# A change to a kernel

A Trainium2 kernel in raw Bass. Each change is traced through the code before it is run; then its result is given, and at the end why.

## The inputs

The reference program's inputs, by name, type and shape:

~~~text
x: float32 [8, 512, 1024]
ctx_512: float32 [8, 512, 256]
L0_ffn_select_weight: float32 [8, 1024, 8]
L0_ffn_select_mean_diff: float32 [8, 1024]
L0_ffn_imp_center: float32 [8]
L0_ffn_imp_slope: float32 [8]
L0_ffn_lora_update: float32 [8, 1024, 8]
L0_ffn_lora_degen: float32 [8, 1024, 8]
L0_ffn_bias_w: float32 [8, 1024]
L0_ffn_debias_w: float32 [8, 1024]
~~~

## The kernel

This version passes the check below. Parts that the changes do not touch are left out, as marked.

~~~python
import concourse.bass as bass
from concourse import mybir
from contextlib import ExitStack
def xattn_ffn(nc: bass.Bass, x, ctx_in, sel_w, sel_mu, imp_center, imp_slope, lora_up, lora_dn,
              bias_w, debias_w, out):
    f32, f16 = mybir.dt.float32, mybir.dt.float16
    ALU = mybir.AluOpType
    ACT = mybir.ActivationFunctionType
    AX = mybir.AxisListType
    P = 128
    B, S, E = x.shape
    CE = ctx_in.shape[2]
    D = 32
    KV = CE // D
    G = E // D // KV
    ST = S // P
    CB = CE // P
    NX, _, NS = sel_w.shape
    EC = E // P
    UNITS = B * KV
    TILES = B * ST
    EPS = 1e-5
    UP = 16.0
    EXP_SCALE = 1.0 / (UP * UP * D ** 0.5)
    SHIFT_UNIT = 4096.0
    NP3 = 3 * D
    STACK = NP3 + 1
    NE = NX * NS
    WC = 2 * NE + NX
    ONE_ROW = 96
    assert NE + NX <= ONE_ROW and G * D == P and S == 512 and NE + NX <= P
    q_scr = nc.dram_tensor("q_split", [B, 2, KV, P, S], f16, kind="Internal").ap()
    k_scr = nc.dram_tensor("k_split", [B, 2, CB, P, S], f16, kind="Internal").ap()
    o_scr = nc.dram_tensor("x_attended", [B, S, G, KV, D], f32, kind="Internal").ap()
    def wait(eng, sem, count):
        if not isinstance(count, int) or count > 0:
            eng.wait_ge(sem, count)
    with ExitStack() as keep:
        sem = lambda name: keep.enter_context(nc.semaphore(name))
        ident = keep.enter_context(nc.sbuf_tensor("ident", [P, P], f32))
        ones = keep.enter_context(nc.sbuf_tensor("ones", [P, P], f32))
        power = keep.enter_context(nc.sbuf_tensor("power", [P, 1], f32))
        consts_set, ident_set = sem("consts_set"), sem("ident_set")
        SLOTS = 4
        q_stack = keep.enter_context(nc.sbuf_tensor("q_stack", [STACK, SLOTS, G, S], f16))
        k_stack = keep.enter_context(nc.sbuf_tensor("k_stack", [STACK, SLOTS, S], f16))
        high_mem = keep.enter_context(nc.sbuf_tensor("high_mem", [P, SLOTS * S], f32))
        highs = high_mem[:].bitcast(f16).rearrange("p (k l s) -> p k l s", k=2, l=SLOTS)
        q_high, k_high = highs[:, 0], highs[:, 1]
        s_in = [sem(f"s_in{i}") for i in range(SLOTS)]
        m_in = [sem(f"m_in{i}") for i in range(SLOTS)]
        rows_set = sem("rows_set")
        def load_unit(sp, u):
# ... lines 54 to 61 stand in the diff
            for row, part in enumerate((0, 1, 0)):
                sp.dma_start(k_stack[row * D:(row + 1) * D, slot], k_scr[b, part, c, rows]).then_inc(s_in[slot], 16)
        GROUPS, EARLY = 4, 2
        xa_early = [keep.enter_context(nc.sbuf_tensor(f"xa{i}", [P, ST, E], f32)) for i in range(EARLY)]
        t_in = [sem(f"t_in{i}") for i in range(GROUPS * ST)]
        a_tiles = o_scr.rearrange("b (t p) g h d -> (b t) p (g h d)", p=P)
        kb = lambda name, shape: keep.enter_context(nc.sbuf_tensor(name, shape, f32))
        sel_sb = kb("sel_sb", [P, NX, EC, NS])
        upd_sb = kb("upd_sb", [P, NX, EC, NS])
        deg_sb = kb("deg_sb", [P, NX, EC, NS])
        deg_cols = kb("deg_cols", [P, EC, NE])
        mu_sb = kb("mu_sb", [P, NX, EC])
        deb_sb = kb("deb_sb", [P, NX, EC])
        w_all = kb("w_all", [P, EC, WC])
# ... lines 76 to 83 stand in the diff
        rank = kb("rank", [P, NX])
        w_in, b_in, zeroed, prep, folded = sem("w_in"), sem("b_in"), sem("zeroed"), sem("prep"), sem("folded")
        down_turned, down_copied, cst_done = sem("down_turned"), sem("down_copied"), sem("cst_done")
        with ExitStack() as own:
            sb = lambda name, shape, dt: own.enter_context(nc.sbuf_tensor(name, shape, dt))
            BANKS, SUMS = 3, 3
            row_max = sb("row_max", [P, 2, G * ST], f32)
            shift = sb("shift", [G * ST, 2, P], f16)
            v_in = sb("v_in", [P, 2, ST, D], f32)
            probs = sb("probs", [P, 2, ST, G, S], f32)
            sums = sb("sums", [P, SUMS, G, S], f32)
            den_t = sb("den_t", [P, S], f32)
            inv = sb("inv", [P, 2, S // D], f32)
            o_t = sb("o_t", [P, 2, S], f32)
            HALF = KV // 2
# ... lines 99 to 106 stand in the diff
            rstd = sb("rstd", [P, 2], f32)
            neg_mean = sb("neg_mean1", [P, 2], f32)
            psum = own.enter_context(nc.psum_tensor("psum", [P, 8, S], f32))
            s_ps, st_ps, o_ps = psum[:, 0:G], psum[:, G:G + BANKS], psum[:, G + BANKS]
            tail_mem = probs[:].rearrange("p s t g c -> p s (t g c)")
            as_tiles = lambda v: v.rearrange("p (t e) -> p t e", e=E)
            xa = xa_early + [as_tiles(tail_mem[:, s, 0:ST * E]) for s in range(2)]
            x_out = as_tiles(tail_mem[:, 1, ST * E:2 * ST * E])
            mixT = tail_mem[:, 0, ST * E:ST * E + ST * P].rearrange("p (t m) -> p t m", t=ST)
            y = as_tiles(prod_mem[:])
            yT = high_mem[:].rearrange("p (t c m) -> p t c m", t=2, m=P)
            stats3 = sb("stats3", [P, 2, 2, 6], f32)
# ... lines 119 to 124 left out
            rows = upd_sb[:].rearrange("p n c s -> p (n c s)")[:, 0:12 * ST * NX].rearrange(
                "p (j t n) -> p j t n", j=12, t=ST)
            y_sq = sb("y_sq", [P, 2, ST], f32)
            top = sb("top", [P, 2, ST], f32)
            z_e = sb("z_e", [P, ST, NX], f32)
            x_scale = sb("x_scale", [P, GROUPS, ST], f32)
            skip_part = sb("skip_part", [P, ST], f32)
            shift_in = [sem("shift_in0"), sem("shift_in1")]
            v_sem = [sem("v_in0"), sem("v_in1")]
            a_out = [sem("a_out0"), sem("a_out1")]
            xo_in, o_scaled = [sem("xo_in0"), sem("xo_in1")], sem("o_scaled")
            max_scored, reduced, max_turned = sem("max_scored"), sem("reduced"), sem("max_turned")
# ... lines 137 to 142 stand in the diff
            turned, high_done, low_done = sem("turned"), sem("high_done"), sem("low_done")
            split_out = sem("split_out")
            o_taken, den_taken, inv_made, o_made = sem("o_taken"), sem("den_taken"), sem("inv_made"), sem("o_made")
            t_out = [sem(f"t_out{i}") for i in range(ST)]
            ln_chain, gate_chain = sem("ln_chain"), sem("gate_chain")
            var_ready3, rstd_done3, y_done = sem("var_ready3"), sem("rstd_done3"), sem("y_done")
            y_turned, yT_done, z_done = sem("y_turned"), sem("yT_done"), sem("z_done")
            z_read, e_ready, e_done, mix_done = sem("z_read"), sem("e_ready"), sem("e_done"), sem("mix_done")
            mix_turned, mixT_done, r_done, final = sem("mix_turned"), sem("mixT_done"), sem("r_done"), sem("final")
            block = own.enter_context(nc.Block())
            NSC = ST * G
# ... lines 154 to 159 stand in the diff
            whole = lambda n: FIRST <= n < TILES
# ... lines 161 to 166 stand in the diff
                    scores = [("score", u, n) for n in range(BEGIN[u % 2][t], BEGIN[u % 2][t + 1])] if live(u) else []
                    half = MIDST[u % 2][t] - BEGIN[u % 2][t]
                    if u % 2 == 1 and t < PIECES and whole(tile_of(u)):
                        filled.append(("part", tile_of(u), t))
                    filled += scores[:half]
                    if t == 2 and live(u + 1):
                        filled.append(("max", u + 1, 0))
                    filled += scores[half:]
                    if t == (ST - 1 if u % 2 == 1 else 2) and live(u - 1):
# ... lines 176 to 191 left out
            pair = lambda first: psum[:, first:first + 2].rearrange("p a s -> p (a s)")
            r_ps = pair(G + BANKS - 1)
            LAST_R = 6
# ... lines 195 to 200 stand in the diff
            o_tiles = out.rearrange("b (t p) e -> (b t) p e", p=P)
            @block.gpsimd
            def _(pool):
# ... lines 204 to 210 left out
                def inverse_root(n):
                    k = n % 2
                    wait(pool, var_ready, n + 1)
                    wait(pool, xn_done, n - 1)
                    pool.tensor_tensor(rstd[:, k:k + 1], var_eps[:, k:k + 1], power[:], ALU.pow
                                       ).then_inc(rstd_done, 1)
# ... lines 217 to 223 stand in the diff
                pool.memset(mix[:], 0.0).then_inc(zeroed, 1)
                for n in range(NX):
                    pool.memset(rank[:, n:n + 1], float(NX - n)).then_inc(zeroed, 1)
# ... lines 227 to 234 stand in the diff
                    wait(pool, o_taken, u + 1)
                    turned_rows = o_t[:, u % 2].rearrange("p (a d) -> p a d", d=D)
                    pool.tensor_tensor(turned_rows, turned_rows,
                                       inv[:, u % 2].unsqueeze(2).to_broadcast([P, S // D, D]),
                                       ALU.mult).then_inc(o_scaled, 1)
                    wait(pool, xo_in[half], 16 * G * HALF * (u // KV + 1))
                    wait(pool, o_scaled, u + 1)
                    pool.tensor_tensor(o_all[:, half, :, h, :], o_all[:, half, :, h, :], turned_rows,
                                       ALU.add).then_inc(o_made, 1)
                def row_root(q, k, t):
# ... lines 245 to 252 left out
                    pool.tensor_scalar(neg_mr[:, k, t:t + 1], mv3[:, k, t, 0:1], rstd3[:, k, t:t + 1], -1.0,
                                       ALU.mult, ALU.mult).then_inc(rstd_done3, 1)
                for u in range(-AHEAD, UNITS + 2):
                    if u == UNITS + 1:
                        row_root(1, 1, 0)
                    if live(u - 1):
                        wait(pool, exped, NSC * u)
                        wait(pool, den_done, u - 1)
                        pool.tensor_tensor(sums[:, (2 * u - 1) % SUMS], probs[:, (u - 1) % 2, 2],
                                           probs[:, (u - 1) % 2, 3], ALU.add).then_inc(back_done, 1)
                    if live(u - 2):
                        normalise(u - 2)
                    if u % 2 == 1 and whole(tile_of(u) + 1):
                        inverse_root(tile_of(u) + 1)
# ... lines 267 to 269 left out
                    if live(u):
                        wait(pool, exped, NSC * u + NSC // 2)
                        wait(pool, den_done, u - 1)
                        pool.tensor_tensor(sums[:, 2 * u % SUMS], probs[:, u % 2, 0], probs[:, u % 2, 1],
                                           ALU.add).then_inc(front_done, 1)
                for n in range(ST + 1, TILES):
                    row_root(n // ST, n // ST % GROUPS, n % ST)
            @block.sync
# ... lines 278 to 294 stand in the diff
                                 shift[:, u % 2, :]).then_inc(shift_in[u % 2], 16)
                def load_v(u):
                    wait(sp, pv_done, ST * (u - 1))
                    sp.dma_start(v_in[:, u % 2], ctx_in[u // KV, :, u % KV * D:(u % KV + 1) * D]
                                 .rearrange("(t p) d -> p t d", p=P)).then_inc(v_sem[u % 2], 16)
                def store_half(u):
                    b, half = u // KV, u // HALF % 2
                    wait(sp, o_made, u + 1)
                    for g in range(G):
                        sp.dma_start(o_scr[b, :, g, half * HALF:(half + 1) * HALF, :]
                                     .rearrange("(a c) h d -> c a (h d)", c=D),
                                     o_all[g * D:(g + 1) * D, half].rearrange("c a h d -> c a (h d)")
                                     ).then_inc(a_out[half], 16)
                def load_addend(j, g):
                    b, half = j // 2, j % 2
                    wait(sp, a_out[half], 64 * b)
                    for h in range(HALF):
# ... lines 312 to 336 stand in the diff
                        store_split(n - 1)
# ... lines 338 to 346 stand in the diff
                        store_half(u - 3)
# ... lines 348 to 357 stand in the diff
                    if UNITS - KV <= u < UNITS:
                        n = u - (UNITS - KV)
                        sp.dma_start(xa_early[n // ST][:, n % ST, :], a_tiles[n]).then_inc(t_in[n], 16)
# ... lines 361 to 385 left out
                steps(sp, body)
                for t in range(ST):
                    sp.wait_ge(t_out[t], 16 * B)
# ... lines 389 to 396 stand in the diff
                        last = pe.matmul(s_ps[:, g, :], q_high[rows, u % SLOTS, t * P:(t + 1) * P],
                                         k_high[rows, u % SLOTS, :], start=True, stop=True)
                    last.then_inc(max_scored, 1)
                def bank_free(*use):
# ... lines 401 to 405 left out
                    if what == "den":
                        pe.wait_ge(den_taken, u + 1)
                    if what == "part":
# ... lines 409 to 421 stand in the diff
                    if begin == 0:
                        wait(pe, s_in[u % SLOTS], 96 * (u // SLOTS + 1))
                        wait(pe, shift_in[u % 2], 16 * (u // 2 + 1))
                    for n in range(begin, end):
                        t, g = n // G, n % G
                        bank_free("score", u, n)
                        for row in range(0, P, D):
                            last = pe.matmul(st_ps[row:row + D, bank_of["score", u, n], :],
                                             k_stack[:, u % SLOTS, t * P + row:t * P + row + D],
                                             q_stack[:, u % SLOTS, g, :], start=True, stop=True)
                        last.then_inc(scored, 1)
                def gather(u, t):
# ... lines 434 to 438 left out
                    wait(pe, exped, NSC * u + G * (t + 1))
                    for g in range(G):
                        last = pe.matmul(o_ps[g * D:(g + 1) * D, :], v_in[:, u % 2, t, :],
                                         probs[:, u % 2, t, g, :], start=(t == 0), stop=(t == ST - 1))
                    last.then_inc(pv_done, 1)
# ... lines 444 to 450 left out
                def last_denominators(u):
                    wait(pe, back_done, u + 1)
                    for g in range(G):
                        last = pe.matmul(st_ps[g * D:(g + 1) * D, bank_of["den", u, 0], :], ones[:, 0:D],
                                         sums[:, (2 * u + 1) % SUMS, g, :], start=False, stop=True)
                    last.then_inc(den_done, 1)
                def turn_max(u):
                    wait(pe, reduced, ST * (u + 1))
                    bank_free("max", u, 0)
                    pe.transpose(st_ps[0:G * ST, bank_of["max", u, 0], 0:P], row_max[:, u % 2, :], ident[:]).then_inc(max_turned, 1)
                def turn_down(half):
                    pe.wait_ge(prep, 1)
                    wait(pe, down_copied, half)
                    for i in range(4):
# ... lines 465 to 471 stand in the diff
                              ).then_inc(folded, 1)
                pe.wait_ge(consts_set, 3)
                for n in range(FIRST):
                    for i in range(PIECES):
                        turn_part(n, i)
                pe.wait_ge(rows_set, 1)
                for u in range(-AHEAD, UNITS + 2):
# ... lines 479 to 494 stand in the diff
                            if live(u - 1):
                                gather(u - 1, ST - 1)
                        elif live(u):
                            gather(u, t - 1)
                        if t == 2 and live(u + 1):
                            turn_max(u + 1)
                        if live(u):
                            score_keys(u, MIDST[u % 2][t], BEGIN[u % 2][t + 1])
                        if t == (ST - 1 if u % 2 == 1 else 2) and live(u - 1) and live(u):
                            first_denominators(u - 1)
                def turn(q, t):
# ... lines 506 to 510 left out
                    for c in range(EC):
                        last = pe.transpose(y_ps[:, t % 2, c, :], y[:, t % 2, c:E:EC], ident[:])
                    last.then_inc(y_turned, 1)
                def project(q, t):
# ... lines 515 to 521 left out
                    for c in range(EC):
                        last = pe.matmul(z_ps[:, t % 2, 0:WC], yT[:, t % 2, c, :], w_all[:, c, :],
                                         start=(c == 0), stop=(c == EC - 1))
                    last.then_inc(z_done, 1)
                def turn_mix(q):
# ... lines 527 to 531 left out
                    for t in range(ST):
                        last = pe.transpose(mix_ps[:, t, :], mix[:, t, :], ident[:])
                    last.then_inc(mix_turned, 1)
                def result(q, t):
                    n = ST * q + t
                    wait(pe, mixT_done, q + 1)
                    if n - 1 in SPREAD and n - 3 not in SPREAD:
                        wait(pe, yT_done, ST * B + n - (ST * B - LAST_R) - 2)
                    else:
                        wait(pe, final, previous(n) + 1)
                    for half in range(2):
                        last = pe.matmul(result_bank(n)[:, half * 512:(half + 1) * 512], mixT[:, t, :],
                                         down[:, half * 512:(half + 1) * 512], start=True, stop=True)
                    last.then_inc(r_done, 1)
# ... lines 546 to 581 left out
            def _(act):
                def copy_down(half):
                    act.wait_ge(down_turned, half + 1)
                    act.activation(down[0:NE, :].rearrange("m (p c) -> m c p", c=EC)[:, 4 * half:4 * half + 4, :],
                                   o_ps[0:NE].rearrange("m (c p) -> m c p", p=P), ACT.Copy
                                   ).then_inc(down_copied, 1)
                def copy_constants():
                    act.wait_ge(folded, 1)
                    act.activation(cst[:], o_ps[:, 0:WC + 2 * NX], ACT.Copy).then_inc(cst_done, 1)
                    act.wait_ge(cst_done, 1)
                    act.activation(neg_slope[:], cst[:, WC + NX:], ACT.Copy, scale=-1.0).then_inc(cst_done, 1)
                def make_shift(u):
                    wait(act, max_turned, u + 1)
                    wait(act, shift_in[u % 2], 16 * (u // 2))
                    act.activation(shift[:, u % 2, :], st_ps[0:G * ST, bank_of["max", u, 0], 0:P], ACT.Copy,
                                   scale=-1.0 / SHIFT_UNIT).then_inc(shift_made, 1)
# ... lines 598 to 604 stand in the diff
                    wait(act, rstd_done, n + 1)
                    act.activation(xn[:, n % 2], xn[:, n % 2], ACT.Copy, scale=rstd[:, n % 2:n % 2 + 1]
                                   ).then_inc(xn_done, 1)
# ... lines 608 to 634 stand in the diff
                                   xa[k][:, t, :].rearrange("p (g h d) -> p h g d", h=KV, g=G),
                                   ACT.Identity, scale=rstd3[:, k, t:t + 1], bias=neg_mr[:, k, t:t + 1]).then_inc(y_done, 1)
                for u in range(-AHEAD, UNITS):
                    tile = tile_of(u)
                    def centring_pass():
                        if u % 2 == 0 and whole(tile):
                            scale_centred(tile)
                        if u % 2 == 1 and whole(tile + 1):
                            centre(tile + 1)
# ... lines 644 to 652 stand in the diff
                        if live(u):
                            s = u % 2
                            for n in range(BEGIN[u % 2][t], BEGIN[u % 2][t + 1]):
                                keys, g = n // G, n % G
# ... lines 657 to 659 left out
                                if n == MIDST[u % 2][2] and live(u + 1):
# ... lines 661 to 664 left out
                                act.activation(probs[:, s, keys, g, :], st_ps[:, bank_of["score", u, n], :], ACT.Exp,
                                               scale=EXP_SCALE).then_inc(exped, 1)
# ... lines 667 to 708 left out
                        normalise(q + 1, after, 3)
                        copy_yT(q + 1, 2)
# ... lines 711 to 736 stand in the diff
                    wait(dve, max_scored, ST * u + t + 1)
                    dve.reduce_max(row_max[:, u % 2, t:G * ST:ST], s_ps[:], AX.X).then_inc(reduced, 1)
# ... lines 739 to 746 left out
                def invert(u):
                    wait(dve, den_taken, u + 1)
                    wait(dve, o_made, u - 1)
                    dve.reciprocal(inv[:, u % 2, :], den_t[:, 0:S:D]).then_inc(inv_made, 1)
                def moments(n):
# ... lines 752 to 761 stand in the diff
                    dve.bn_aggr(mv[:, n % 2], stats[:, n % 2]).then_inc(mv_done, 1)
                def guard(n):
                    k = n % 2
                    dve.wait_ge(mv_done, n + 1)
                    dve.tensor_scalar(neg_mean[:, k:k + 1], mv[:, k, 0:1], -1.0, None, ALU.mult)
                    dve.tensor_scalar_add(var_eps[:, k:k + 1], mv[:, k, 1:2], EPS).then_inc(var_ready, 1)
                def low_part(n, i):
                    cols = slice(n % 2 * P, (n % 2 + 1) * P)
# ... lines 770 to 784 stand in the diff
                    variance(n)
                    guard(n)
                statistics(0)
                for n in range(FIRST):
# ... lines 789 to 795 stand in the diff
                    n, s = ST * q + t, t % 2
                    wait(dve, t_in[ST * k + t], 16 * (q // GROUPS + 1))
                    dve.bn_stats(stats3[:, s, 0, :], xa[k][:, t, 0:512])
                    dve.bn_stats(stats3[:, s, 1, :], xa[k][:, t, 512:1024]).then_inc(ln_chain, 1)
                    dve.wait_ge(ln_chain, LN * n + 1)
# ... lines 801 to 808 stand in the diff
                            low_part(n, t)
                        if t == 0 and live(u - 2) and u % 2 == 0:
                            take_denominators(u - 2)
                        if t == 0 and live(u - 1):
# ... lines 813 to 826 stand in the diff
                        if u * ST + t in range(ST * UNITS - 6, ST * UNITS - 2):
                            row_moments(0, 0, u * ST + t - (ST * UNITS - 6))
                def read_z(q, pair):
                    n = ST * q + 2 * pair
                    wait(dve, mix_done, q)
                    wait(dve, z_done, n + 2)
                    dve.tensor_tensor(z_sb[:, 2 * pair:2 * pair + 2, :], z_ps[:, :, 0:WC],
                                      cst[:, 0:WC].unsqueeze(1).to_broadcast([P, 2, WC]), ALU.subtract
                                      ).then_inc(z_read, 1)
                row = lambda j: rows[:, j]
                over = lambda v: v.unsqueeze(1).to_broadcast([P, ST, NX])
# ... lines 838 to 862 left out
                def gates(q, k):
# ... lines 864 to 878 left out
                    dve.tensor_tensor(mix[:, :, 0:NE].rearrange("p t (n s) -> p t n s", n=NX),
                                      z_sb[:, :, NE:2 * NE].rearrange("p t (n s) -> p t n s", n=NX),
                                      mix[:, :, NE:NE + NX].unsqueeze(3).to_broadcast([P, ST, NX, NS]),
                                      ALU.mult).then_inc(mix_done, 1)
                    assert count[0] == GATE, count
                def finish(q, k, t):
# ... lines 885 to 891 left out
                    for g in range(G):
                        last = dve.scalar_tensor_tensor(out=by_head(x_out[:, t, :], g),
# ... lines 894 to 897 left out
                    last.then_inc(final, 1)
                def body(q, k, more, before):
                    following = more and not (isinstance(q, int) and q == B - 1)
                    after, last = (k + 1) % GROUPS, (k - 1) % GROUPS
# ... lines 902 to 949 left out
~~~

## The check

Each version is built for the chip and then run in the instruction-level simulator with its race detector on. The run must end, and the outputs must be finite and agree with the reference within bounds. A version can fail by a data race, a semaphore race, a deadlock, NaN or inf, wrong values, a read of memory that it has not written, or a refusal by the build. The simulator fills memory that was never written with NaN and refuses most reads of bytes that still belong to an earlier tile.

## Change 1, to the kernel above

~~~diff
--- before.py
+++ after.py
@@ -54,8 +54,9 @@
             b, h, slot = u // KV, u % KV, u % SLOTS
             c, rows = h * D // P, slice(h * D % P, h * D % P + D)
             high = k_scr[b, 0, c, rows]
-            sp.dma_start(q_high[:, slot], q_scr[b, 0, h]).then_inc(m_in[slot], 16)
-            sp.dma_start(k_high[:, slot], high.unsqueeze(0).to_broadcast([G, D, S])).then_inc(m_in[slot], 16)
+            if u > 0:
+                sp.dma_start(q_high[:, slot], q_scr[b, 0, h]).then_inc(m_in[slot], 16)
+                sp.dma_start(k_high[:, slot], high.unsqueeze(0).to_broadcast([G, D, S])).then_inc(m_in[slot], 16)
             by_group = lambda part: q_scr[b, part, h].rearrange("(g d) s -> d g s", d=D)
             for row, part in enumerate((0, 0, 1)):
                 sp.dma_start(q_stack[row * D:(row + 1) * D, slot], by_group(part)).then_inc(s_in[slot], 16)
@@ -76,8 +77,6 @@
         down = kb("down", [P, E])
         mix = kb("mix", [P, ST, P])
         prod_mem = kb("prod_mem", [P, 2 * KV * P])
-        prod = xa_early[0][:].rearrange("p t e -> p (t e)")[:, 0:3 * NX * NS * EC].rearrange(
-            "p (k n s c) -> p k n s c", k=3, n=NX, s=NS)
         c_part = kb("c_part", [P, WC + 2 * NX])
         cst = kb("cst", [P, WC + 2 * NX])
         neg_slope = kb("neg_slope", [P, NX])
@@ -99,8 +98,20 @@
             o_all = sb("o_all", [P, 2, S // D, HALF, D], f32)
             xin, xn = xa_early[EARLY - 1][:, 0:2], xa_early[EARLY - 1][:, 2:4]
             cin = sb("cin", [P, 2, CE], f32)
-            q_parts = prod_mem[:].bitcast(f16).rearrange("p (l h s) -> p l h s", l=2, h=KV)
-            k_parts = sb("k_parts", [P, 2, CB, 2 * P], f16)
+            first_use = probs[:, 1].rearrange("p t g s -> p (t g s)")
+            Q_PART, K_PART, PRODUCTS = KV * 2 * P, CB * 2 * P, 3 * NX * NS * EC
+            cin_early = first_use[:, Q_PART + K_PART:Q_PART + K_PART + ST * CE].rearrange("p (n e) -> p n e", e=CE)
+            prod = first_use[:, Q_PART + K_PART + ST * CE:Q_PART + K_PART + ST * CE + PRODUCTS].rearrange(
+                "p (k n s c) -> p k n s c", k=3, n=NX, s=NS)
+            q_main = prod_mem[:].bitcast(f16).rearrange("p (l h s) -> p l h s", l=2, h=KV)
+            k_main = sb("k_parts", [P, 2, CB, 2 * P], f16)
+            q_early = first_use[:, 0:Q_PART].bitcast(f16).rearrange("p (l h s) -> p l h s", l=2, h=KV)
+            k_early = first_use[:, Q_PART:Q_PART + K_PART].bitcast(f16).rearrange("p (l c s) -> p l c s", l=2, c=CB)
+            UPFRONT = 2 + ST
+            x_tile = lambda n: xa_early[0][:, n - 2] if 2 <= n < UPFRONT else xin[:, n % 2]
+            c_tile = lambda n: cin_early[:, n - 2] if 2 <= n < UPFRONT else cin[:, n % 2]
+            q_parts_of = lambda n: q_early if n // 2 == 1 else q_main
+            k_parts_of = lambda n: k_early if n // 2 == 1 else k_main
             stats = sb("stats", [P, 2, 2, 6], f32)
             mv = sb("mv", [P, 2, 2], f32)
             var_eps = sb("var_eps", [P, 2], f32)
@@ -137,6 +148,8 @@
             shift_made, scored, exped, pv_done = sem("shift_made"), sem("scored"), sem("exped"), sem("pv_done")
             front_done, back_done, den_done = sem("front_done"), sem("back_done"), sem("den_done")
             x_in = [sem("x_in0"), sem("x_in1")]
+            x_first = [sem(f"x_first{i}") for i in range(UPFRONT)]
+            first_in, early_out = sem("first_in"), sem("early_out")
             stats_done, mv_done, var_ready = sem("stats_done"), sem("mv_done"), sem("var_ready")
             rstd_done, xn_done = sem("rstd_done"), sem("xn_done")
             centred = sem("centred")
@@ -154,6 +167,7 @@
             AHEAD = 2
             LEAD = ST + ST // 2
             live = lambda u: 0 <= u < UNITS
+            stored = lambda pairs: 32 * (pairs - 1) if pairs > 1 else 32 * pairs
             maxima_at = lambda u, t: ((u * ST + t + LEAD) // ST, (t + LEAD) % ST)
             FIRST, PIECES = ST + 1, 3
             tile_of = lambda u: (u + AHEAD) // 2 + FIRST
@@ -161,6 +175,7 @@
             BEGIN = ((0, 4, 9, 13, NSC), (0, 4, 8, 12, NSC))
             MIDST = ((2, 6, 11, 15), (2, 6, 10, 14))
             CENTRE_AT = (13, NSC)
+            DOWN_AT, FOLD_AT = ((-AHEAD, ST - 1), (1 - AHEAD, 0)), (1 - AHEAD, ST - 1)
             filled = [("part", n, i) for n in range(FIRST) for i in range(PIECES)]
             for u in range(-AHEAD, UNITS + 2):
                 for t in range(ST):
@@ -195,6 +210,11 @@
             SPREAD = {ST * B - LAST_R + i: (r_ps, pair(0), pair(2))[i % 3] for i in range(LAST_R)}
             result_bank = lambda n: SPREAD.get(n, r_ps)
             previous = lambda n: n - 3 if n - 3 in SPREAD else n - 1
+            def x_landed(eng, n):
+                if n < UPFRONT:
+                    eng.wait_ge(x_first[n], 32)
+                else:
+                    eng.wait_ge(x_in[n % 2], 32 * ((n - UPFRONT) // 2 + 1))
             def steps(eng, body):
                 for q in range(B + 1):
                     body(q, q % GROUPS, q < B, q > 0)
@@ -217,7 +237,7 @@
                 pool.wait_ge(consts_set, 3)
                 pool.memset(k_stack[NP3:STACK], SHIFT_UNIT).then_inc(rows_set, 1)
                 pool.wait_ge(rows_set, 1)
-                for n in range(2):
+                for n in range(3):
                     inverse_root(n)
                 pool.memset(c_part[:], 0.0).then_inc(zeroed, 1)
                 pool.memset(down[:], 0.0).then_inc(zeroed, 1)
@@ -227,8 +247,31 @@
                 pool.wait_ge(zeroed, 3 + NX)
                 pool.memset(down[ONE_ROW:ONE_ROW + 1, :], 1.0).then_inc(zeroed, 1)
                 pool.wait_ge(zeroed, 4 + NX)
-                for n in range(2, FIRST + 1):
+                for n in range(3, FIRST):
                     inverse_root(n)
+                pool.wait_ge(w_in, 80)
+                for n, w in enumerate((sel_sb, upd_sb)):
+                    pool.tensor_copy(w_all[:, :, n * NE:(n + 1) * NE].rearrange("p c (n s) -> p c n s", n=NX),
+                                     w[:].rearrange("p n c s -> p c n s"))
+                pool.tensor_copy(deg_cols[:].rearrange("p c (n s) -> p c n s", n=NX),
+                                 deg_sb[:].rearrange("p n c s -> p c n s"))
+                pool.tensor_scalar(w_all[:, :, 2 * NE:], mu_sb[:].rearrange("p n c -> p c n"), -2.0, None,
+                                   ALU.mult).then_inc(prep, 1)
+                inverse_root(FIRST)
+                for n, (w, m) in enumerate(((sel_sb, mu_sb), (upd_sb, deb_sb))):
+                    pool.tensor_tensor(prod[:, n], w[:].rearrange("p n c s -> p n s c"),
+                                       m[:].unsqueeze(2).to_broadcast([P, NX, NS, EC]), ALU.mult)
+                pool.tensor_scalar(prod[:, 2, :, 1, :], mu_sb[:], -1.0, None, ALU.mult).then_inc(prep, 1)
+                pool.wait_ge(prep, 2)
+                pool.tensor_tensor(prod[:, 2, :, 0, :], prod[:, 2, :, 1, :], mu_sb[:], ALU.mult).then_inc(prep, 1)
+                pool.wait_ge(prep, 3)
+                both, mean = prod[:, 0:2].rearrange("p k n s c -> p (k n s) c"), prod[:, 2, :, 0, :]
+                for i, width in enumerate((4, 2, 1)):
+                    for terms, total in ((both, c_part[:, 0:2 * NE]), (mean, c_part[:, 2 * NE:WC])):
+                        sum_to = total.unsqueeze(2) if width == 1 else terms[:, :, 0:width]
+                        last = pool.tensor_tensor(sum_to, terms[:, :, 0:width], terms[:, :, width:2 * width], ALU.add)
+                    last.then_inc(prep, 1)
+                    pool.wait_ge(prep, 4 + i)
                 def normalise(u):
                     half, h = u // HALF % 2, u % HALF
                     wait(pool, inv_made, u + 1)
@@ -278,17 +321,29 @@
             def _(sp):
                 def load_x(n):
                     b, t = n // ST, n % ST
-                    wait(sp, centred, n - 1)
-                    wait(sp, turned, PIECES * (n - 2) + 1)
-                    sp.dma_start(xin[:, n % 2, :], x[b, t * P:(t + 1) * P, :]).then_inc(x_in[n % 2], 16)
-                    sp.dma_start(cin[:, n % 2, :], ctx_in[b, t * P:(t + 1) * P, :]).then_inc(x_in[n % 2], 16)
+                    last_use = n - UPFRONT if n < UPFRONT + 2 else n - 2
+                    landed = x_first[n] if n < UPFRONT else x_in[n % 2]
+                    if n >= UPFRONT:
+                        sp.wait_ge(centred, last_use + 1)
+                        sp.wait_ge(turned, PIECES * last_use + 1)
+                    sp.dma_start(x_tile(n), x[b, t * P:(t + 1) * P, :]).then_inc(landed, 16)
+                    sp.dma_start(c_tile(n), ctx_in[b, t * P:(t + 1) * P, :]).then_inc(landed, 16)
+                def load_first_highs(pair):
+                    last = 2 * pair + 1
+                    cols = slice(2 * pair * P, 2 * (pair + 1) * P)
+                    sp.wait_ge(high_done, PIECES * last + 2)
+                    sp.dma_start(q_high[:, 0, cols], q_parts_of(last)[:, 0, 0, :]).then_inc(first_in, 16)
+                    for g in range(G):
+                        sp.dma_start(k_high[g * D:(g + 1) * D, 0, cols], k_parts_of(last)[0:D, 0, 0, :]
+                                     ).then_inc(first_in, 16)
                 def store_split(n):
                     b, cols = n // ST, slice((n - 1) % ST * P, (n % ST + 1) * P)
+                    landed = early_out if n // 2 == 1 else split_out
                     wait(sp, low_done, PIECES * (n + 1))
                     sp.dma_start(q_scr[b, :, :, :, cols].rearrange("l h p s -> p (l h) s"),
-                                 q_parts[:].rearrange("p l h s -> p (l h) s")).then_inc(split_out, 16)
+                                 q_parts_of(n)[:].rearrange("p l h s -> p (l h) s")).then_inc(landed, 16)
                     sp.dma_start(k_scr[b, :, :, :, cols].rearrange("l h p s -> p (l h) s"),
-                                 k_parts[:].rearrange("p l h s -> p (l h) s")).then_inc(split_out, 16)
+                                 k_parts_of(n)[:].rearrange("p l h s -> p (l h) s")).then_inc(landed, 16)
                 def send_shift(u):
                     wait(sp, shift_made, u + 1)
                     sp.dma_start(q_stack[NP3:STACK, u % SLOTS].rearrange("r g s -> r (g s)"),
@@ -312,25 +367,32 @@
                         cols = slice(((half * HALF + h) * G + g) * D, ((half * HALF + h) * G + g + 1) * D)
                         sp.dma_start(o_all[g * D:(g + 1) * D, half, :, h, :],
                                      x[b, :, cols].rearrange("(a c) d -> c a d", c=D)).then_inc(xo_in[half], 16)
-                for n in range(2):
+                for n in range(FIRST):
                     load_x(n)
                 for dst, src in ((sel_sb, sel_w), (upd_sb, lora_up), (deg_sb, lora_dn)):
                     sp.dma_start(dst[:].rearrange("p n c s -> p n (c s)"),
                                  src.rearrange("n (p c) s -> p n (c s)", c=EC)).then_inc(w_in, 16)
                 sp.dma_start(mu_sb[:], sel_mu.rearrange("n (p c) -> p n c", c=EC)).then_inc(w_in, 16)
                 sp.dma_start(deb_sb[:], debias_w.rearrange("n (p c) -> p n c", c=EC)).then_inc(w_in, 16)
-                for n in range(ST):
-                    load_x(n + 2)
-                    if n % 2 == 1:
-                        store_split(n)
-                load_x(ST + 2)
-                sp.wait_ge(split_out, 64)
-                for u in range(SLOTS):
-                    load_unit(sp, u)
+                load_first_highs(0)
+                store_split(1)
+                load_x(FIRST)
                 sp.wait_ge(zeroed, 3)
                 sp.dma_start(down[NE:NE + NX, :], bias_w).then_inc(b_in, 16)
                 sp.dma_start(c_part[0:1, WC:WC + NX], imp_center.rearrange("(o n) -> o n", o=1)).then_inc(b_in, 16)
                 sp.dma_start(c_part[0:1, WC + NX:], imp_slope.rearrange("(o n) -> o n", o=1)).then_inc(b_in, 16)
+                load_first_highs(1)
+                store_split(3)
+                load_x(FIRST + 1)
+                sp.wait_ge(split_out, 32)
+                sp.wait_ge(early_out, 32)
+                load_unit(sp, 0)
+                load_unit(sp, 1)
+                load_v(0)
+                load_unit(sp, 2)
+                send_shift(0)
+                load_x(FIRST + 2)
+                load_unit(sp, 3)
                 for u in range(-AHEAD, UNITS + 2):
                     n = tile_of(u)
                     if u % 2 == 0 and (n - 1) % 2 == 1 and FIRST <= n - 1 < TILES:
@@ -338,9 +400,9 @@
                     if SLOTS <= u + 3 < UNITS:
                         wait(sp, scored, NSC * u)
                         if (u + 3) % KV == 0:
-                            sp.wait_ge(split_out, 64 * ((u + 3) // KV + 1))
+                            sp.wait_ge(split_out, stored(2 * ((u + 3) // KV + 1)))
                         load_unit(sp, u + 3)
-                    if live(u + 1):
+                    if live(u) and live(u + 1):
                         load_v(u + 1)
                         send_shift(u + 1)
                     if live(u - 3) and (u - 3) % HALF == HALF - 1:
@@ -348,10 +410,10 @@
                     if live(u + 1):
                         for g in ((1,), (2, 3), (), (0,))[u % HALF]:
                             load_addend((u + 1) // HALF, g)
-                    if u % 2 == 0 and n + 2 < TILES:
+                    if live(u) and u % 2 == 0 and n + 2 < TILES:
                         load_x(n + 2)
                     if u == UNITS - KV:
-                        sp.wait_ge(prep, 5)
+                        sp.wait_ge(prep, 6)
                         for half in range(2):
                             sp.wait_ge(a_out[half], 64 * EARLY)
                         sp.wait_ge(low_done, PIECES * TILES)
@@ -389,8 +451,10 @@
             @block.tensor
             def _(pe):
                 def score_rows(u, t):
-                    if t == 0:
-                        wait(pe, m_in[u % SLOTS], 16 * 2 * (u // SLOTS + 1))
+                    if u == 0 and t == 0:
+                        pe.wait_ge(first_in, 16 * 2 * (G + 1))
+                    elif t == 0:
+                        pe.wait_ge(m_in[u % SLOTS], 16 * 2 * (u // SLOTS + (u % SLOTS > 0)))
                     wait(pe, reduced, ST * u + t)
                     for g in range(G):
                         rows = slice(g * D, (g + 1) * D)
@@ -409,13 +473,13 @@
                         pe.wait_ge(low_done, PIECES * u + n + 1)
                 def turn_part(n, i):
                     if i == 0:
-                        wait(pe, x_in[n % 2], 32 * (n // 2 + 1))
+                        x_landed(pe, n)
                     else:
                         wait(pe, xn_done, n + 1)
                     bank_free("part", n, i)
                     bank = st_ps[:, bank_of["part", n, i], :]
                     for c in range(CB if i == 0 else KV // 2):
-                        src = cin[:, n % 2] if i == 0 else xn[:, n % 2, (i - 1) * E // 2:i * E // 2]
+                        src = c_tile(n) if i == 0 else xn[:, n % 2, (i - 1) * E // 2:i * E // 2]
                         last = pe.transpose(bank[:, c * P:(c + 1) * P], src[:, c * P:(c + 1) * P], ident[:])
                     last.then_inc(turned, 1)
                 def score_keys(u, begin, end):
@@ -465,7 +529,7 @@
                         last = pe.transpose(o_ps[0:NE, i * P:(i + 1) * P], deg_cols[:, 4 * half + i, :], ident[:])
                     last.then_inc(down_turned, 1)
                 def fold_constants():
-                    pe.wait_ge(prep, 5)
+                    pe.wait_ge(prep, 6)
                     pe.wait_ge(b_in, 48)
                     pe.wait_ge(down_copied, 2)
                     pe.matmul(o_ps[:, 0:WC + 2 * NX], ones[:], c_part[:], start=True, stop=True
@@ -479,16 +543,16 @@
                     for t in range(ST):
                         if live(maxima_at(u, t)[0]):
                             score_rows(*maxima_at(u, t))
-                        if u == -AHEAD and t >= ST // 2:
-                            turn_down(t - ST // 2)
-                        if u == 1 - AHEAD and t == 0:
-                            fold_constants()
                         if t == ST - 1 and live(u - 1) and live(u) and u % 2 == 0:
                             last_denominators(u - 1)
                         if t == 0 and live(u - 2) and u % 2 == 0:
                             last_denominators(u - 2)
                         if u % 2 == 1 and t < PIECES and whole(tile_of(u)):
                             turn_part(tile_of(u), t)
+                        if (u, t) in DOWN_AT:
+                            turn_down(DOWN_AT.index((u, t)))
+                        if (u, t) == FOLD_AT:
+                            fold_constants()
                         if live(u):
                             score_keys(u, BEGIN[u % 2][t], MIDST[u % 2][t])
                         if t == 0:
@@ -598,7 +662,7 @@
                 def centre(n):
                     wait(act, var_ready, n + 1)
                     wait(act, turned, PIECES * (n - 1))
-                    act.activation(xn[:, n % 2], xin[:, n % 2, :], ACT.Identity, scale=1.0,
+                    act.activation(xn[:, n % 2], x_tile(n), ACT.Identity, scale=1.0,
                                    bias=neg_mean[:, n % 2:n % 2 + 1]).then_inc(centred, 1)
                 def scale_centred(n):
                     act.wait_ge(centred, n + 1)
@@ -608,27 +672,33 @@
                 def high_part(n, i):
                     cols = slice(n % 2 * P, (n % 2 + 1) * P)
                     wait(act, turned, PIECES * n + i + 1)
-                    if n % 2 == 0 and i == 0:
-                        wait(act, split_out, 32 * (n // 2))
+                    if n % 2 == 0 and i == 0 and n >= ST:
+                        act.wait_ge(split_out, stored(n // 2))
                     bank = st_ps[:, bank_of["part", n, i], :]
                     if i == 0:
-                        act.activation(k_parts[:, 0, :, cols],
+                        act.activation(k_parts_of(n)[:, 0, :, cols],
                                        bank[:, 0:CE].rearrange("p (c s) -> p c s", s=P), ACT.Copy, scale=UP
                                        ).then_inc(high_done, 1)
                     else:
-                        act.activation(q_parts[:, 0, 4 * i - 4:4 * i, cols],
+                        act.activation(q_parts_of(n)[:, 0, 4 * i - 4:4 * i, cols],
                                        bank.rearrange("p (c s) -> p c s", s=P), ACT.Copy, scale=UP
                                        ).then_inc(high_done, 1)
-                for n in range(FIRST):
-                    centre(n)
+                high_part(0, 0)
+                centre(0)
+                scale_centred(0)
+                high_part(0, 1)
+                centre(1)
+                high_part(0, 2)
+                for n in range(1, FIRST):
+                    high_part(n, 0)
                     scale_centred(n)
-                    for i in range(PIECES):
+                    centre(n + 1)
+                    for i in range(1, PIECES):
                         high_part(n, i)
-                centre(FIRST)
                 def normalise(q, k, t):
                     n = ST * q + t
                     if n == 0:
-                        act.wait_ge(split_out, 64 * B)
+                        act.wait_ge(split_out, stored(2 * B))
                     wait(act, rstd_done3, 2 * n + 2)
                     wait(act, y_turned, n - 1)
                     act.activation(y[:, t % 2, :].rearrange("p (h g d) -> p h g d", h=KV, g=G),
@@ -644,9 +714,9 @@
                     for t in range(ST):
                         if u % 2 == 1 and t < PIECES and whole(tile):
                             high_part(tile, t)
-                        if u == -AHEAD and t >= ST // 2:
-                            copy_down(t - ST // 2)
-                        if u == 1 - AHEAD and t == 0:
+                        if (u, t) in DOWN_AT:
+                            copy_down(DOWN_AT.index((u, t)))
+                        if (u, t) == FOLD_AT:
                             copy_constants()
                         if t == ST - 1 and not live(u):
                             centring_pass()
@@ -711,26 +781,6 @@
                 steps(act, body)
             @block.vector
             def _(dve):
-                def ffn_weights():
-                    dve.wait_ge(w_in, 80)
-                    dve.wait_ge(zeroed, 4 + NX)
-                    for n, w in enumerate((sel_sb, upd_sb)):
-                        dve.tensor_copy(w_all[:, :, n * NE:(n + 1) * NE].rearrange("p c (n s) -> p c n s", n=NX),
-                                        w[:].rearrange("p n c s -> p c n s"))
-                    dve.tensor_copy(deg_cols[:].rearrange("p c (n s) -> p c n s", n=NX),
-                                    deg_sb[:].rearrange("p n c s -> p c n s"))
-                    dve.tensor_scalar(w_all[:, :, 2 * NE:], mu_sb[:].rearrange("p n c -> p c n"), -2.0, None,
-                                      ALU.mult).then_inc(prep, 1)
-                    for n, (w, m) in enumerate(((sel_sb, mu_sb), (upd_sb, deb_sb))):
-                        dve.tensor_tensor(prod[:, n], w[:].rearrange("p n c s -> p n s c"),
-                                          m[:].unsqueeze(2).to_broadcast([P, NX, NS, EC]), ALU.mult)
-                    dve.scalar_tensor_tensor(out=prod[:, 2, :, 0, :], in0=mu_sb[:], scalar=-1.0, in1=mu_sb[:],
-                                             op0=ALU.mult, op1=ALU.mult).then_inc(prep, 1)
-                    dve.wait_ge(prep, 2)
-                    for n in range(2):
-                        dve.reduce_sum(c_part[:, n * NE:(n + 1) * NE],
-                                       prod[:, n].rearrange("p n s c -> p (n s) c"), AX.X).then_inc(prep, 1)
-                    dve.reduce_sum(c_part[:, 2 * NE:WC], prod[:, 2, :, 0, :], AX.X).then_inc(prep, 1)
                 def largest(u, t):
                     if t == 0:
                         wait(dve, max_turned, u - 1)
@@ -752,10 +802,10 @@
                     first_moments(n)
                     last_moments(n)
                 def first_moments(n):
-                    dve.wait_ge(x_in[n % 2], 32 * (n // 2 + 1))
-                    dve.bn_stats(stats[:, n % 2, 0, :], xin[:, n % 2, 0:512])
+                    x_landed(dve, n)
+                    dve.bn_stats(stats[:, n % 2, 0, :], x_tile(n)[:, 0:512])
                 def last_moments(n):
-                    dve.bn_stats(stats[:, n % 2, 1, :], xin[:, n % 2, 512:1024]).then_inc(stats_done, 1)
+                    dve.bn_stats(stats[:, n % 2, 1, :], x_tile(n)[:, 512:1024]).then_inc(stats_done, 1)
                 def variance(n):
                     dve.wait_ge(stats_done, n + 1)
                     wait(dve, xn_done, n - 1)
@@ -770,15 +820,15 @@
                     dve.wait_ge(high_done, PIECES * n + i + 1)
                     bank = st_ps[:, bank_of["part", n, i], :]
                     if i == 0:
-                        dve.scalar_tensor_tensor(out=k_parts[:, 1, :, cols],
+                        dve.scalar_tensor_tensor(out=k_parts_of(n)[:, 1, :, cols],
                                                  in0=bank[:, 0:CE].rearrange("p (c s) -> p c s", s=P), scalar=UP,
-                                                 in1=k_parts[:, 0, :, cols], op0=ALU.mult, op1=ALU.subtract
+                                                 in1=k_parts_of(n)[:, 0, :, cols], op0=ALU.mult, op1=ALU.subtract
                                                  ).then_inc(low_done, 1)
                     else:
                         heads = slice(4 * i - 4, 4 * i)
-                        dve.scalar_tensor_tensor(out=q_parts[:, 1, heads, cols],
+                        dve.scalar_tensor_tensor(out=q_parts_of(n)[:, 1, heads, cols],
                                                  in0=bank.rearrange("p (c s) -> p c s", s=P), scalar=UP,
-                                                 in1=q_parts[:, 0, heads, cols], op0=ALU.mult, op1=ALU.subtract
+                                                 in1=q_parts_of(n)[:, 0, heads, cols], op0=ALU.mult, op1=ALU.subtract
                                                  ).then_inc(low_done, 1)
                 def statistics(n):
                     moments(n)
@@ -789,7 +839,6 @@
                     statistics(n + 1)
                     for i in range(PIECES):
                         low_part(n, i)
-                ffn_weights()
                 LN = 2
                 ARGS, GATE = 7, 15
                 def row_moments(q, k, t):
@@ -801,8 +850,10 @@
                     dve.bn_aggr(mv3[:, k, t, :], stats3[:, s]).then_inc(ln_chain, 1)
                 for u in range(-AHEAD, UNITS + 1):
                     n = tile_of(u)
-                    early, late = u % 2 == 0 and whole(n + 1), u % 2 == 1 and whole(n)
+                    early, late = live(u) and u % 2 == 0 and whole(n + 1), u % 2 == 1 and whole(n)
                     for t in range(ST):
+                        if u == 1 - AHEAD and t == 2:
+                            statistics(FIRST + 1)
                         if live(maxima_at(u, t)[0]):
                             largest(*maxima_at(u, t))
                         if late and t < PIECES:
@@ -813,14 +864,14 @@
                             take_rows(u - 1)
                         if t == 1 and live(u - 2):
                             invert(u - 2)
-                        if early and t == 0 and u == -AHEAD:
+                        if early and t == 0 and u == 0:
                             first_moments(n + 1)
                         if early and t == 1:
                             last_moments(n + 1)
                         if early and t == 2:
                             variance(n + 1)
                             guard(n + 1)
-                        if u % 2 == 1 and t == ST - 1 and whole(tile_of(u + 1) + 1):
+                        if live(u) and u % 2 == 1 and t == ST - 1 and whole(tile_of(u + 1) + 1):
                             first_moments(tile_of(u + 1) + 1)
                         if t == ST - 1 and live(u - 1) and live(u) and u % 2 == 0:
                             take_denominators(u - 1)
~~~

### Trace

**Step 1. Hunks in order.**
- `load_unit`: unit 0 no longer loads `q_high`/`k_high`, so `m_in[0]` loses 32.
- `prod` leaves `xa_early[0]`. `first_use` = `probs[:, 1]` now holds `q_early`, `k_early`, `cin_early` and `prod`.
- `x_tile`, `c_tile`, `q_parts_of`, `k_parts_of` choose buffers by tile.
- New semaphores: six `x_first`, `first_in`, `early_out`. New helpers: `stored`, `DOWN_AT`, `FOLD_AT`, `x_landed`.
- Pool: takes over the FFN weight preparation; `inverse_root` is reordered.
- SP: `load_x`, `load_first_highs`, `store_split` and the startup order; load conditions; `prep` 6.
- PE: `score_rows`, `turn_part`, and the places of `turn_down` and `fold_constants`.
- ACT: startup order, `high_part` waits, destinations.
- DVE: `ffn_weights` removed; `statistics(FIRST + 1)` at u=-1, t=2.

**Step 2. Does `first_use` fit?** E=1024, D=32, G=4, KV=8, ST=4, S=512. CE=KV*D=256, CB=2, EC=8. `probs[:, 1]` has 4*4*512 = 8192 floats. Q_PART=2048, K_PART=512, `cin_early` 1024. PRODUCTS=24*NE, at most 2304 because `NE + NX <= ONE_ROW`. The sum is at most 5888, and the four parts are disjoint. 2048 floats give 4096 f16 = 2*8*256, and 512 give 1024 = 2*2*256. Shapes agree.

**Step 3. Tile loads.** Tiles 0..5 use `x_first[n]`, with 32 each. Tiles 2..5 use `xa_early[0][:, 0..3]` and `cin_early[:, 0..3]`. Tile 6 has last_use 0, so it needs centred 1 and turned 1, the last readers of `xin[:, 0]`/`cin[:, 0]`. Tile 7 needs centred 2 and turned 4. Tile 8 has last_use 6: centred 7, turned 19. `x_in` waits are 32 for 6 and 7, then 64 for 8. Each tile is loaded once: 0..4, 5, 6, 7 at startup, 8 at u=0. These counts match the buffers.

**Step 4. Pool preparation.** Could `prod` be read before it lands? `prep` reaches 1 after `w_all`/`deg_cols`, 2 after the products, 3 after `prod[:, 2, :, 0, :]`, then 4, 5, 6; `wait_ge(prep, 2)`, `3` and `4 + i` follow. Each element stays on its own partition, hence its own Q7 core. Widths 4, 2, 1 fold eight terms, and -mu times mu gives the old -mu². `c_part` was cleared under `zeroed`, waited at `3 + NX`; the DMA touches columns from WC on. All operands are SBUF. The removed DVE wait on `4 + NX` stands on Pool before `prep`.

**Step 5. Startup for deadlock.** ACT runs high(0,0), centre 0, scale 0, high(0,1), centre 1, high(0,2), then for n=1 high(1,0), scale 1, centre 2, and so on. `centre(2)` needs var_ready 3; DVE gives it in `statistics(2)`, which needs xn_done 1, already made by scale 0, and follows low(0,*). At n=4, `centre(5)` needs tile 5 loaded; SP issues it after high_done 5 and low_done 6. `inverse_root(5)` needs var_ready 6 and xn_done 4, and `scale_centred(5)` comes at u=-2, t=3. Tile 6's statistics at u=-1 need `load_x(6)`, issued after low_done 12. No cycle appears.

`send_shift(0)` blocks SP until unit 0's maximum is turned at u=-1, t=2. PE needs `first_in` and `m_in[1]` by then, and `load_unit(sp, 1)` precedes the block. `load_x(7)` is wanted only at u=0. The printed lines do not show where ACT calls `make_shift(0)`. Pool's `inverse_root(6)` at u=-1 finds var_ready 7 from the moved statistics.

**Step 6. Unit 0 high rows.** `load_first_highs(0)` waits high_done 5: tile 0's three, then (1,0) and (1,1), covering k and heads 0..3. Pair 1 waits 11. Each pair issues 1+4 DMAs, so `first_in` totals 160 = `16 * 2 * (G + 1)`. For unit 4, slot 0, `m_in` is 32*(1+0); for unit 5, 64. Both match the increments. Slot 0 is reloaded only after `scored` 16, which follows the PE wait on `first_in`.

**Step 7. Split counts.** Pair 0 adds 32 to `split_out`, pair 1 adds 32 to `early_out`, pairs 2 and 3 bring 64 and 96. `stored(2)`=32 guards tile 4, `stored(3)`=64 tile 6, `stored(4)`=96 unit 8. `load_unit(sp, 0)` follows both 32s. These agree.

**Step 8. Reuse of `first_use`.** Unit 1's Exp writes `probs[:, 1]`. `early_out` precedes its loads, `first_in` is waited on PE before, `cin_early` reads are earlier PE work, and `fold_constants` waits `prep` 6 before unit 0's keys. Every tenant is out.

**Step 9. Reuse of `q_main`/`k_main` by tile 4.** Who reads them? `store_split(1)`, on `split_out`, DVE's `low_part` for tiles 0 and 1, on `low_done`, and now `load_first_highs(0)`: `q_parts_of(1)[:, 0, 0, :]` and four `k_parts_of(1)[0:D, 0, 0, :]`, on `first_in`. Tile 4 gives `n // 2 == 2`, so ACT writes `k_main[:, 0, :, 0:128]` in `high_part(4, 0)` and `q_main[:, 0, 0:4, 0:128]` in `high_part(4, 1)`. Its waits are `turned` 13 and `split_out` 32. Neither is `first_in`. `turned` 13 comes from `turn_part(4, 0)`, whose printed waits are `x_first[4]` and, through `bank_free`, `low_done`. The only `first_in` wait is PE's, in `score_rows(0, 0)` at u=-2, t=2, after all five startup tiles are turned. No semaphore chain therefore puts the five DMA reads before ACT's write of the same bytes.

Does the queue order it? All are issued from SP, highs first. The Trainium skill's DMA page says completion is not FIFO per issuing engine. It also says that within one queue of one engine a later completion implies earlier descriptors have finished reading. The transfers have 128 or 32 outer rows, so k is 16 for each, and on silicon `split_out` 32 probably does cover the reads. That is an inference through ring order rather than a wait on these DMAs' own semaphore, and whether the race detector grants it is not shown.

**Step 10. Remaining places.** `turn_down(1)` waits `down_copied` 1, and the fold waits 2 before rewriting `o_ps`. The wait before `gather(0, 0)` overwrites `o_ps` is in left-out lines. `xa_early[0]` is refilled only after `low_done` for all tiles, past every `x_tile` read.

**Step 11. Weighing.** Counts, space and startup order hold. The one gap is tile 4's write to `q_main`/`k_main` against unit 0's direct loads from them, which `first_in` should guard and does not. If queue order is not credited, the detector reports a write against an unordered DMA read. If it is credited, the version should pass. The forecast leans to a data race there.

Verdict before the run: it fails with a data race (chance of passing: 45 in 100).

### Result

The version passed the check. It also gave the right result on a Trainium2 chip.

## Why change 1 passed

A near version failed with a data race:

~~~text
RaceCondition: Single-core race (core 0)
READ(c_part) without proper synchronization with prior op WRITE(c_part) which is Pool instruction #41, but this READ is only synchronized with Pool instructions through #40.
Prior Instruction I-109 :  PL TensorTensor wait:S[prep]>=5 out=[dt.float32@c_part_set:[[152, 128], [1, 128]]] in=[dt.float32@probs_set+11776:[[16384, 128], [8, 128]], dt.float32@probs_set+11777:[[16384, 128], [8, 128]]] op=AluOpType.add 
[cut]
~~~

From that version to this one:

~~~diff
--- before.py
+++ after.py
@@ -414,5 +414,5 @@
                         load_x(n + 2)
                     if u == UNITS - KV:
-                        sp.wait_ge(prep, 5)
+                        sp.wait_ge(prep, 6)
                         for half in range(2):
                             sp.wait_ge(a_out[half], 64 * EARLY)
@@ -530,5 +530,5 @@
                     last.then_inc(down_turned, 1)
                 def fold_constants():
-                    pe.wait_ge(prep, 5)
+                    pe.wait_ge(prep, 6)
                     pe.wait_ge(b_in, 48)
                     pe.wait_ge(down_copied, 2)
~~~

The riskiest count is `prep`. On DVE it ended at 5: one after the copies, one after the products, three from `reduce_sum`. On Pool it reaches 1, 2, 3, and the loop over widths `(4, 2, 1)` adds 4, 5, 6. Only the last trip has `width == 1`, where `sum_to` is `total.unsqueeze(2)`, so `c_part` gets its sums under increment 6. `pe.wait_ge(prep, 6)` in `fold_constants` covers it.

The near version waited for 5. I-109 starts on `prep>=5`, writes 128 columns of `c_part` (152 per row, so NE=64, NX=8) and reads `probs` at 11776, where `prod` begins (8192+2048+512+1024). It is the width-1 sum, instruction #41; a wait for 5 orders only through #40. The reader is not named; it is likely the fold matmul. Its other waits, `b_in` and `down_copied`, do not order that sum.

The rule comes from the code and the message: where one semaphore, raised by the writing engine's compute, alone orders the reader, the wait must reach an increment on the final write or after it. The SP wait in hunk 1 guards the refill of `xa_early`, where `prod` no longer lies, so it does not bear on this race. The near version on a chip: not run.

The trace in hindsight. Step 9 went wrong. It took the lack of a `first_in` wait before tile 4's `high_part` as an open gap, and step 11 forecast a data race from it. The ordering was in lines it quoted. `load_first_highs(0)` is issued before `store_split(1)` on SP, and `high_part(4, 0)` waits `split_out` 32, the full count of both stores. These have 128 outer rows, so each uses all 16 engines. Within one queue of one SDMA engine, a later packet's write comes after an earlier packet's read. Each highs load has therefore finished reading on every engine. The step cited this read clause and did not rely on it. The simulator reported no race there, though it does not say which rule it credited.

Steps 4 and 8 counted `prep` to 6 correctly, but neither said that the sixth increment is the one covering `c_part`.

To carry over. When a reduction moves to another engine as several steps, recount its semaphore and match each wait to the step that writes the final result. Before calling a DMA read unordered, check whether a later full-count store on the same SP queue and all 16 engines already orders it.
